# A change to a kernel

A Trainium2 kernel in raw Bass. Each change is traced through the code before it is run; then its result is given, and at the end why.

## The inputs

From the reference program:

~~~python
kernel_name = 'mk_vit_tower_d1_tok_img1024_r4_3bfeac'
~~~

The reference program's inputs, by name, type and shape:

~~~text
x: float32 [16, 4, 128, 256]
L0_tok_w1: float32 [32, 128]
L0_tok_b1: float32 [32]
L0_tok_w2: float32 [512, 32]
L0_tok_b2: float32 [512]
L0_attn_W_qkv: float32 [768, 256]
L0_attn_b_qkv: float32 [768]
L0_attn_W_o: float32 [256, 256]
L0_attn_b_o: float32 [256]
L0_ffn_gate_w: float32 [64, 256]
L0_ffn_gate_bias: float32 [64]
L0_ffn_eg_w: float32 [64, 128, 256]
L0_ffn_eu_w: float32 [64, 128, 256]
L0_ffn_ed_w: float32 [64, 256, 128]
L0_ffn_sg_w: float32 [256, 256]
L0_ffn_su_w: float32 [256, 256]
L0_ffn_sd_w: float32 [256, 256]
~~~

## The kernel

This version passes the check below. Parts that the changes do not touch are left out, as marked.

~~~python
import concourse.bass as bass
from concourse import mybir
from contextlib import ExitStack
F32 = mybir.dt.float32
BF16 = mybir.dt.bfloat16
I32 = mybir.dt.int32
ALU = mybir.AluOpType
ACT = mybir.ActivationFunctionType
AX = mybir.AxisListType.X
SP, PE, POOL = mybir.EngineType.SP, mybir.EngineType.PE, mybir.EngineType.Pool
SCALAR, VECTOR = mybir.EngineType.Activation, mybir.EngineType.DVE
P = 128
NB = 16
NG = 4
D = 256
KT = D // P
TOKENS = NB * P
HID = 32
HEADS, HD = 16, 16
GH = 4
NGRP = HEADS // GH
E, INTER, TOPK = 64, 128, 6
EG, TOPG = 8, 4
EPS = 1e-5
BIG = 3.0e38
# ... lines 26 to 33 stand in the diff
NT = TURNS * U
# ... lines 35 to 46 stand in the diff
def wait(eng, sem, n):
    if not isinstance(n, int) or n > 0:
        eng.wait_ge(sem, n)
# ... lines 50 to 56 stand in the diff
        def psum(name):
            return ctx.enter_context(nc.psum_tensor(name, [P, 512], F32))
        def sem(name):
            return ctx.enter_context(nc.semaphore(name))
        const_sb = sb("const_sb", [P, C_COLS])
        def c(name, rows=P):
            at, n = C_AT[name]
            return const_sb[0:rows, at:at + n]
        ident = c("ident")
        ident_b = sb("ident_b", [P, P], BF16)
        causal_b = sb("causal_b", [P, GH, P], BF16)
# ... lines 68 to 74 stand in the diff
        b2_sb = sb("b2_sb", [P, NG])
        wqkv_sb = sb("wqkv_sb", [P, KT, 3 * D])
        bqkv_sb = sb("bqkv_sb", [P, 6])
        bv_wide = sb("bv_wide", [P, KT, P])
        wo_sb = sb("wo_sb", [P, KT, D])
# ... lines 80 to 92 left out
        h_all = sb("h_all", [P, NB, D])
# ... lines 94 to 104 left out
        prob = sb("prob", [P, 2, GH, P])
        probt = sb("probt", [P, 2, GH, P])
        ot_sb = sb("ot_sb", [P, NGRP, P])
# ... lines 108 to 114 stand in the diff
        gmx = sb("gmx", [P, EG + TOPG])
        gmx8 = sb("gmx8", [P, 8])
# ... lines 117 to 119 left out
        top8 = sb("top8", [P, 8])
        topr = sb("topr", [P, E + 2])
# ... lines 122 to 128 stand in the diff
        wraw = sb("wraw", [P, TOPK])
        wjunk = sb("wjunk", [P, TOPK, E])
        slot_ix = sb("slot_ix", [P, 2, TOPK], I32)
# ... lines 132 to 143 stand in the diff
        slot_i = sb("slot_i", [1, NTAB + U], I32)
# ... lines 145 to 163 stand in the diff
        s = {}
        def S(name):
            if name not in s:
                s[name] = sem(name)
            return s[name]
        weights_in = {name: S(f"{name}_in") for name in ("w1", "b1", "w2", "b2", "wqkv", "bqkv", "wo", "bo", "gbias",
# ... lines 170 to 176 stand in the diff
                     "prob_transposed", "probt_ready", "pv_done", "ot_ready", "ot_turned", "c2_chain", "o_ready",
                     "o_transposed", "ont_ready", "bias_added", "proj_done", "ln_chain", "x2_ready",
# ... lines 179 to 200 stand in the diff
                step(b, b % 2)
            with eng.Fori(2, 6) as i:
                for par in range(2):
                    step(2 * i + par, par)
# ... lines 205 to 212 left out
        def tile_loop(eng, engine, step, first, drain):
            for t in range(first, U):
                step(0, t, t, False)
            last = eng.value_load(last_turn[0:1, 0:1], min_val=0, max_val=TURNS - 1)
            with eng.Fori(1, TURNS) as i:
                with eng.If(i < last + 1):
                    for q in range(U):
                        step(i, q, U * i + q, False)
            for q in range(drain):
                step(last + 1, q, U * last + (U + q), True)
            return last
        def loaded(src, engine, most):
            why = "the table's making bounds it for any counts"
            _, vals = nc.values_load_multi_w_load_instructions(src, engines=[engine], min_val=0, max_val=max(most),
# ... lines 227 to 236 stand in the diff
                sp.dma_start(x_sb[:, j, :, :], x[j].rearrange("g c d -> c g d")).then_inc(x_in[j], 16)
                if j == 0:
# ... lines 239 to 242 left out
            sp.dma_start(const_sb[:], const).then_inc(const_in, 16)
# ... lines 244 to 246 left out
            sp.dma_start(bo_sb[:], bo.to_broadcast([P, D])).then_inc(weights_in["bo"], 16)
            for j in range(1, 4):
                sp.dma_start(x_sb[:, 4 * j:4 * j + 4, :, :].rearrange("p b g d -> p (b g) d"),
                             x[4 * j:4 * j + 4].rearrange("b g c d -> c (b g) d")).then_inc(x_in[3 + j], 16)
            sp.dma_start(gbias_sb[:], gbias.to_broadcast([P, E])).then_inc(weights_in["gbias"], 16)
            sp.dma_start(gate_sb[:], gate).then_inc(weights_in["gate"], 16)
# ... lines 253 to 271 stand in the diff
            def load_tile(i, q, t, tail):
                u, uq = t + 1, (q + 1) % U
                at, slot, ex, fresh = loaded(tab_i[0:1, ds(u, 1), :].rearrange("p a b -> p (a b)"), SP,
                                             (SLOTS, RING - 1, E - 1, 1))
# ... lines 276 to 296 stand in the diff
                v, a, d = b + 1, b + 2, b - 3
                if has(v):
                    pool.wait_ge(S("ln1_done"), v + 1)
                    hb = h_all[:, ds(v, 1), :].rearrange("p a d -> p (a d)")
                    nc.gpsimd.tensor_tensor(hb, hb, bo_sb[:], ALU.add).then_inc(S("bias_added"), 1)
                if has(d):
                    pool.wait_ge(S("row_ready"), d + 1)
                    pool.sem_inc(S("pool_step"), 1)
                    for k in range(TOPK):
# ... lines 306 to 312 stand in the diff
                    for m in range(2):
                        nc.gpsimd.tensor_tensor(
                            kmask[:, par, 8 * m:8 * m + 8, :],
                            kt[:, par, m, :].unsqueeze(1).to_broadcast([P, 8, P]),
# ... lines 317 to 333 stand in the diff
            def sum_image(b):
                act.wait_ge(x_in[min(b, 3 + b // 4)], 16)
                if summed[0]:
                    act.wait_ge(S("sum_act"), summed[0])
                summed[0] += 1
                nc.scalar.activation(junk, x_sb[:, b, :, :].rearrange("p g d -> p (g d)"), ACT.Identity,
                                     accum_out=xsum[:, b:b + 1]).then_inc(S("sum_act"), 1)
            def mixing_tanh(part):
                lo, hi = PARTS[part]
                act.wait_ge(S("tok_hid"), 2 * part + 1)
                nc.scalar.activation(gel[:, 3, lo:hi], gel[:, 2, lo:hi], ACT.Tanh, scale=0.7978845608028654).then_inc(
                    S("tok_tanh"), 1)
            def mixing_exp(part):
                lo, hi = PARTS[part]
                act.wait_ge(S("tok_shift"), part + 1)
# ... lines 349 to 354 left out
            def shared_tanh(j):
                for m in range(2):
                    act.wait_ge(S("gu_done"), 4 * j + m + 1)
                    wait(act, S("sh_chain"), 2 * (j - 1) + m + 1)
                    nc.scalar.activation(sth[:, m, :], psG[m][:], ACT.Tanh, scale=0.5).then_inc(S("gu_tanh"), 1)
            def step(b, par):
                a, v, cc, d, q = b + 2, b + 1, b - 1, b - 2, 1 - par
# ... lines 362 to 366 left out
                def exp(img, g):
# ... lines 368 to 370 left out
                    for j in range(GH):
                        last = nc.scalar.activation(prob[:, sp, j, :], psS[sp][:, j * P:(j + 1) * P], ACT.Exp,
                                                    bias=nmax[:, sp, j:j + 1], scale=HD ** -0.5)
                    last.then_inc(S("exp_done"), 1)
                def turn(g):
# ... lines 376 to 439 left out
                if isinstance(b, int) and b == 0:
                    mixing_tanh(1)
# ... lines 442 to 453 stand in the diff
                u = t + 1
                if not tail:
                    act.wait_ge(S("xt_done"), u + 1)
                    wait(act, S("up_done"), u - 1)
                    nc.scalar.copy(xt[:, (q + 1) % 2].rearrange("p a k -> p (a k)"),
                                   psT[(q + 1) % 2][:, 0:D]).then_inc(S("xt_ready"), 1)
                if has(t, 0, NT) and not tail:
                    act.wait_ge(S("up_done"), t + 1)
                    wait(act, S("h_ready"), t - 1)
                    nc.scalar.activation(silu[:, q % 2, :], psS[q % 2][:, 0:INTER], ACT.Silu).then_inc(
                        S("silu_done"), 1)
                if has(t - 1, 0, NT):
                    act.wait_ge(S("h_turned"), t)
# ... lines 467 to 477 stand in the diff
            def link(ins, chain, base, count):
                count[0] += 1
                ins.then_inc(S(chain), 1)
                dve.wait_ge(S(chain), base + count[0])
            def start(chain):
# ... lines 483 to 490 stand in the diff
            nc.vector.memset(nt_f[:, 0:1], 1.0)
            nc.vector.memset(tabf[:, 0:1], -1.0)
# ... lines 493 to 495 left out
            def sum_image(b):
                dve.wait_ge(x_in[min(b, 3 + b // 4)], 16)
                nc.vector.reduce_sum(xsum[:, b:b + 1], x_sb[:, b, :, :].rearrange("p g d -> p (g d)"),
                                     axis=AX).then_inc(S("sum_dve"), 1)
            def lk(ins):
                link(ins, "tok_chain", 0, tok)
            def hidden(part):
                lo, hi = PARTS[part]
                n, at = hi - lo, psC if part else psA
                dve.wait_ge(weights_in["b1"], 16)
                dve.wait_ge(S("tok_h"), part + 1)
# ... lines 507 to 510 left out
                nc.vector.tensor_tensor(g[2], g[0], g[1], ALU.mult).then_inc(S("tok_hid"), 1)
# ... lines 512 to 515 left out
                        nc.vector.tensor_copy(causal_b[:, k, :], c("causal"))
                    nc.vector.tensor_copy(before_b[:], c("before"))
                    nc.vector.tensor_copy(upto_b[:], c("upto", E)).then_inc(S("consts_ready"), 1)
# ... lines 519 to 524 left out
            def weights(part):
                lo, hi = PARTS[part]
                n, at = hi - lo, psC if part else psA
# ... lines 528 to 546 left out
            def image(t, img):
                return t[:, ds(img, 1), :].rearrange("p a d -> p (a d)")
# ... lines 549 to 560 left out
            def root(k, lo, hi, base):
                v, y, r, z = (rs[:, n, lo:hi] for n in range(4))
                dve.wait_ge(S("ln_chain"), base + k)
                def done(ins):
                    ins.then_inc(S("ln_chain"), 1)
# ... lines 566 to 587 left out
            def apply(src, dst, which):
                return nc.vector.tensor_scalar(dst, src, mv[:, which, 0:1], rs[:, 1, which:which + 1],
                                               ALU.subtract, ALU.mult)
# ... lines 591 to 613 left out
            def route(d, q, k):
# ... lines 615 to 625 left out
                def done(ins):
                    ins.then_inc(S("g_chain"), 1)
                if k == 1:
                    done(nc.vector.tensor_reduce(gmx[:, 0:EG], score[:].rearrange("p (g e) -> p g e", g=EG),
                                                 axis=AX, op=ALU.max))
# ... lines 631 to 644 left out
                elif k == 8:
                    nc.vector.tensor_scalar(sel_b[:, q, :], topr[:, 0:E], -BIG, None, ALU.is_equal).then_inc(
                        S("sel_ready"), 1)
                    done(nc.vector.reduce_sum(tsum[:], top8[:, 2:8], axis=AX))
                elif k == 9:
                    done(nc.vector.tensor_scalar(tsum[:], tsum[:], 1e-8, None, ALU.add))
# ... lines 651 to 658 stand in the diff
                if k == 0:
# ... lines 660 to 666 stand in the diff
                    nc.vector.tensor_tensor(key[:], key0[:], sel_b[:, q, :], ALU.mult).then_inc(S("d_chain"), 1)
                elif k == 2:
                    dve.wait_ge(S("d_chain"), 2)
                    nc.vector.max(key8[:], key[:]).then_inc(S("d_chain"), 1)
# ... lines 671 to 677 stand in the diff
                            out=wjunk[:, n, :], in0=key[:], scalar=key8[:, n:n + 1], in1=masked[:, q, 0:E],
# ... lines 679 to 686 stand in the diff
                    nc.vector.scalar_tensor_tensor(out=sth[:, m, :], in0=sth[:, m, :], scalar=1.0, in1=psG[m][:],
                                                   op0=ALU.add, op1=ALU.mult).then_inc(S("sh_mul"), 1)
            def shared_mul(j):
                for m in range(2):
# ... lines 691 to 693 left out
                    nc.vector.scalar_tensor_tensor(out=sht[:, j % 2, m, :], in0=sth[:, m, :], scalar=0.5,
                                                   in1=psU[m][:], op0=ALU.mult, op1=ALU.mult).then_inc(
                        S("sh_chain"), 1)
            def shared_out(j):
                for n in range(4):
                    hb = h_all[:, 4 * j + n, :]
                    dve.wait_ge(S("shared_done"), 4 * j + n + 1)
                    nc.vector.tensor_tensor(hb, hb, psD[n % 2][:, 0:D], ALU.add).then_inc(S("h2_ready"), 1)
            def step(b, par):
                a, v, cc, d, e, q = b + 3, b + 1, b - 1, b - 2, b - 3, 1 - par
# ... lines 704 to 777 left out
                at = ln[0]
                for w in range(lo, hi):
                    dve.wait_ge(S("ln_chain"), at)
                    norm_step(nc.vector.bn_aggr(mv[:, w, :], st[:, w, :]))
                at = ln[0]
# ... lines 783 to 791 left out
                if has(a):
                    dve.wait_ge(S("ln_chain"), at + ROOT + 1)
                    wait(dve, S("xn_transposed"), a - 1)
                    apply(image(h_all, a), xn[:, q, :], 0).then_inc(S("ln1_done"), 1)
# ... lines 796 to 802 stand in the diff
                    shared_gate(0)
                    shared_mul(0)
                if isinstance(b, int) and b == NB + 2:
                    shared_out(0)
            dve.wait_ge(weights_in["bqkv"], 16)
            nc.vector.tensor_copy(bv_wide[:], bqkv_sb[:, 4:6].unsqueeze(2).to_broadcast([P, KT, P])).then_inc(
                S("bv_spread"), 1)
            for n in range(2):
# ... lines 811 to 813 left out
                dve.wait_ge(S("mix_chain"), NG)
                nc.vector.bn_stats(st[:, n, :], image(h_all, n)).then_inc(S("ln_chain"), 1)
# ... lines 816 to 820 left out
            for n in range(2):
                dve.wait_ge(S("ln_chain"), 4 + ROOT + 1)
                apply(image(h_all, n), xn[:, n, :], n).then_inc(S("ln1_done"), 1)
            dve.wait_ge(weights_in["bo"], 16)
            dve.wait_ge(S("bv_projected"), 1)
            nc.vector.tensor_tensor(bo_sb[:], bo_sb[:], psC[:, 0:D], ALU.add).then_inc(S("bias_joined"), 1)
            image_loop(dve, step, -1, NB + 2)
            tn = [0]
# ... lines 829 to 841 stand in the diff
            nc.vector.tensor_scalar(past[:], c("tile", E), cum[:, 0:1], None, ALU.is_ge).then_inc(S("t_rows"), 1)
            dve.wait_ge(S("t_past"), 1)
# ... lines 844 to 854 stand in the diff
            lt(nc.vector.tensor_copy(tabf[:, 1:NTAB + 1], rank))
            nc.vector.tensor_single_scalar(tab_i[:, :, 1], rank_i[:], RING - 1, ALU.bitwise_and)
            lt(nc.vector.tensor_single_scalar(slot_i[:, 2:NTAB + 2], rank_i[:], RING - 1, ALU.bitwise_and))
            nc.vector.tensor_tensor(tab_i[:, :, 3], tabf[:, 1:NTAB + 1], tabf[:, 0:NTAB],
                                    ALU.not_equal).then_inc(S("tab_ready"), 1)
            lt(nc.vector.tensor_scalar(live[:], psX[0:1, 0:NTAB:U][:, 0:TURNS + 1], float(E), None, ALU.is_lt))
            lt(nc.vector.reduce_sum(live[:, 0:1], live[:, 0:TURNS], axis=AX))
            nc.vector.tensor_scalar(last_turn[:], live[:, 0:1], -1.0, None, ALU.add).then_inc(S("tab_ready"), 1)
            nc.vector.tensor_copy(turn_slots[:, :, 0:U],
                                  slot_i[:, 0:(TURNS + 1) * U].rearrange("p (t u) -> p t u", u=U))
# ... lines 865 to 874 stand in the diff
                shared_mul(j)
                shared_out(j)
# ... lines 877 to 910 stand in the diff
                return nc.tensor.matmul(*a, **k)
            def both(dst, lhs, rhs):
                for k in range(KT):
                    last = mm(dst, lhs(k), rhs(k), start=k == 0, stop=k == KT - 1)
                return last
            def mixing_in(part):
                lo, hi = PARTS[part]
                n, at = hi - lo, psC if part else psA
# ... lines 919 to 921 left out
                mm(at[0:HID, 0:n], w1_sb[:], xsum[:, lo:hi], start=True, stop=True).then_inc(S("tok_h"), 1)
            def mixing_out(part):
                lo, hi = PARTS[part]
                n, at = hi - lo, psC if part else psA
                pe.wait_ge(weights_in["w2"], 16)
                pe.wait_ge(S("tok_hid"), 2 * part + 2)
                for g in range(NG):
                    last = mm(at[:, g * n:(g + 1) * n], w2_sb[:, g, :], gel[:, 4, lo:hi], start=True, stop=True)
                last.then_inc(S("tok_w"), 1)
# ... lines 931 to 953 left out
            FIRST_CHUNK = {(NB, 1): 0, (NB, 3): 1, (NB + 1, 1): 2, (NB + 1, 2): 3, (NB + 2, 1): 4}
            def shared_between(b, k):
                part = FIRST_CHUNK.get((b, k)) if isinstance(b, int) else None
# ... lines 957 to 960 left out
            def step(b, par):
                a, v, cc, d, e, q = b + 2, b + 1, b - 1, b - 2, b - 3, 1 - par
# ... lines 963 to 975 left out
                def turn(g):
# ... lines 977 to 979 left out
                    for j in range(GH):
                        last = nc.tensor.transpose(psT[sp][:, j * P:(j + 1) * P], prob[:, sp, j, :], ident)
                    last.then_inc(S("prob_transposed"), 1)
                def pv(g):
# ... lines 984 to 988 left out
                    for j in range(GH):
                        last = mm(psO[32 * j:32 * j + 32, g * P:(g + 1) * P], vaug[:, par, GH * g + j, :],
                                  probt[:, sp, j, :], start=True, stop=True)
                    last.then_inc(S("pv_done"), 1)
                def two(dst, src, done):
                    for k in range(KT):
                        last = nc.tensor.transpose(dst[:, k * P:(k + 1) * P], src[:, k * P:(k + 1) * P], ident)
                    last.then_inc(S(done), 1)
                def project(which):
                    for m in which:
                        last = both(psA[:, m * P:(m + 1) * P], lambda k: wqkv_sb[:, k, m * P:(m + 1) * P],
                                    lambda k: xnt[:, par, k, :])
                    last.then_inc(S("qk_done"), 1)
                if has(b):
                    turn(0)
# ... lines 1004 to 1010 stand in the diff
                    for g in range(NGRP):
                        last = nc.tensor.transpose(psX[:, g * P:(g + 1) * P], ot_sb[:, g, :], ident)
                    last.then_inc(S("ot_turned"), 1)
# ... lines 1014 to 1020 left out
                if has(b):
                    turn(1)
                    scores(b, 3, par)
                shared_between(b, 0)
# ... lines 1025 to 1031 stand in the diff
                    two(psA, xn[:, par, :], "xn_transposed")
                if has(cc):
                    pe.wait_ge(S("o_ready"), cc + 1)
# ... lines 1035 to 1043 left out
                if has(d):
                    pe.wait_ge(S("x2t_ready"), 2 * d + 2)
                    both(psX[:, 0:E], lambda k: x2t[:, k, :], lambda k: gate_sb[:, k, :]).then_inc(
# ... lines 1047 to 1049 left out
                if has(cc):
                    pe.wait_ge(S("ont_ready"), cc + 1)
                    wait(pe, S("x2_ready"), cc)
                    both(psC[:, D:2 * D], lambda k: ont[:, k, :], lambda k: wo_sb[:, k, :]).then_inc(
# ... lines 1054 to 1069 left out
                    project((0, 1))
                if isinstance(b, int) and b == 0:
# ... lines 1072 to 1091 stand in the diff
                        shared_down(j)
# ... lines 1093 to 1099 stand in the diff
                u = t + 1
                if not tail:
                    uq = (q + 1) % U
                    pe.wait_ge(xt_in[uq], 16 * (i + (q + 1) // U) + 16)
                    wait(pe, S("xt_ready"), u - 1)
                    for k in range(KT):
                        last = nc.tensor.transpose(psT[uq % 2][:, k * P:(k + 1) * P],
                                                   xring[:, uq, k * P:(k + 1) * P], ident)
                    last.then_inc(S("xt_done"), 1)
# ... lines 1109 to 1111 left out
                if has(t, 0, NT) and not tail:
                    pe.wait_ge(S("xt_ready"), t + 1)
                    pe.wait_ge(w_in[q], 16 * i + 16)
                    wait(pe, S("h_ready"), t - 1)
                    both(psS[q % 2][:, 0:2 * INTER], lambda k: xt[:, q % 2, k, :],
                         lambda k: wring[:, ds(slots[q + 2], 1), k * 2 * INTER:(k + 1) * 2 * INTER]).then_inc(
# ... lines 1118 to 1123 left out
                    nc.tensor.transpose(ps[4 + vq][:, 0:P], hm[:, vq, :], ident).then_inc(S("h_turned"), 1)
                v = t - 2
                if has(v, 0, NT):
                    vq = q % 2
                    pe.wait_ge(S("ht_ready"), v + 1)
                    wait(pe, S("y_ready"), v - 1)
                    mm(ps[6 + vq][:, 0:D], ht[:, vq, :], wring[:, ds(slots[q], 1), KT * 2 * INTER:WCOLS],
                       start=True, stop=True).then_inc(S("down_done"), 1)
# ... lines 1132 to 1134 left out
def kernel(x, L0_tok_w1, L0_tok_b1, L0_tok_w2, L0_tok_b2, L0_attn_W_qkv, L0_attn_b_qkv, L0_attn_W_o, L0_attn_b_o,
# ... lines 1136 to 1144 left out
    def put(name, v):
        at, n = C_AT[name]
        const[:, at:at + n] = v
    p = np.arange(P)
    put("ident", np.eye(P))
# ... lines 1150 to 1164 stand in the diff
    bqkv = np.asarray(L0_attn_b_qkv)
    arrays = dict(
        x=np.asarray(x), w1t=np.ascontiguousarray(np.asarray(L0_tok_w1).T), b1=np.asarray(L0_tok_b1)[:, None],
        w2t=np.ascontiguousarray(np.asarray(L0_tok_w2).reshape(P, NG, HID).transpose(2, 1, 0)),
# ... lines 1169 to 1181 left out
~~~

## The check

Each version is built for the chip and then run in the instruction-level simulator with its race detector on. The run must end, and the outputs must be finite and agree with the reference within bounds. A version can fail by a data race, a semaphore race, a deadlock, NaN or inf, wrong values, a read of memory that it has not written, or a refusal by the build. The simulator fills memory that was never written with NaN and refuses most reads of bytes that still belong to an earlier tile.

## Change 1, to the kernel above

~~~diff
--- before.py
+++ after.py
@@ -26,8 +26,8 @@
 NEG = -1.0e30
 REGION = TOKENS + P
 SLOTS = E * REGION
-ROW = D + 2 * TOPK + 1
-W_AT, S_AT, ID_AT = D, D + TOPK, D + 2 * TOPK
+ROW = D + 2
+W_AT, TO_AT = D, D + 1
 NTILES = (TOKENS * TOPK - E) // P + E
 U = 12
 TURNS = -(-NTILES // U)
@@ -35,12 +35,13 @@
 SLOTS_AT = -(-(U + 2) // 4) * 4
 NTAB = NT + 2
 RING = 8
-NACC = 3
+NY = 4
+NFIN = 10
 WCOLS = KT * 2 * INTER + D
 _at = 0
 C_AT = {}
-for _name, _n in (("ident", P), ("causal", P), ("before", P), ("head", 8), ("ebase", E), ("ids", NB),
-                  ("pad", ROW), ("upto", E), ("tile", NTAB), ("part", 1)):
+for _name, _n in (("ident", P), ("causal", P), ("before", P), ("head", 8), ("ebase", E),
+                  ("dest", NB * TOPK), ("pad", ROW), ("upto", E), ("tile", NTAB)):
     C_AT[_name] = (_at, _n)
     _at += _n
 C_COLS = _at
@@ -50,7 +51,7 @@
 def build(nc, x, w1t, b1, w2t, b2, wqkv, bqkv, wo, bo, gate, gbias, sgu, sd, wexp, const, out):
     ds = bass.ds
     slots_dram = nc.dram_tensor("slot_rows", (SLOTS + P, ROW), F32, kind="Internal").ap()
-    acc_dram = [nc.dram_tensor(f"acc{a}", (TOKENS + P, D), F32, kind="Internal").ap() for a in range(NACC)]
+    y_dram = nc.dram_tensor("y_rows", (P + TOKENS * TOPK, D), F32, kind="Internal").ap()
     with ExitStack() as ctx:
         def sb(name, shape, dt=F32):
             return ctx.enter_context(nc.sbuf_tensor(name, shape, dt))
@@ -68,7 +69,6 @@
         before_b = sb("before_b", [P, P], BF16)
         ones_b = sb("ones_b", [P, P], BF16)
         upto_b = sb("upto_b", [E, E], BF16)
-        ones_f = sb("ones_f", [P, P])
         w1_sb = sb("w1_sb", [P, HID])
         b1_sb = sb("b1_sb", [HID, 1])
         w2_sb = sb("w2_sb", [HID, NG, P])
@@ -108,7 +108,7 @@
         rden = sb("rden", [P, HEADS])
         o_sb = sb("o_sb", [P, D])
         ont = sb("ont", [P, KT, P])
-        row = sb("row", [P, 2, ROW])
+        row = sb("row", [P, 2, TOPK, ROW])
         x2t = sb("x2t", [P, KT, P])
         gth = sb("gth", [P, E])
         score = sb("score", [P, E])
@@ -122,7 +122,7 @@
         tsum = sb("tsum", [P, 1])
         tinv = sb("tinv", [P, 2])
         sel_b = sb("sel_b", [P, 2, E], BF16)
-        selsum = sb("selsum", [P, E], BF16)
+        selsum = sb("selsum", [P, E + 1], BF16)
         key0 = sb("key0", [P, E])
         key = sb("key", [P, E])
         key8 = sb("key8", [P, 8])
@@ -132,12 +132,13 @@
         late = x_sb[:, :, 2:4, :].rearrange("p b g d -> p b (g d)")
         sth, sht = late[:, 0:2, :], late[:, 2:6, :].rearrange("p (t m) n -> p t m n", t=2)
         cnt_i = sb("cnt_i", [E, 2], I32)
-        nt_f = sb("nt_f", [E, 3])
+        n_f = sb("n_f", [E, 1])
+        n_first = sb("n_first", [1, 1])
+        nt_f = sb("nt_f", [E, 4])
         nt_b = sb("nt_b", [E, 1], BF16)
         cum = sb("cum", [E, 1])
         past = sb("past", [E, NTAB])
-        pad_ix = sb("pad_ix", [1, E], I32)
-        tab = sb("tab", [1, 4, NTAB])
+        tab = sb("tab", [1, 5, NTAB])
         tabf = sb("tabf", [1, NTAB + 1])
         tab_i = sb("tab_i", [1, NTAB, 4], I32)
         rank_i = sb("rank_i", [1, NTAB], I32)
@@ -145,19 +146,15 @@
         turn_slots = sb("turn_slots", [1, TURNS + 1, SLOTS_AT], I32)
         live = sb("live", [1, TURNS + 1])
         last_turn = sb("last_turn", [1, 1], I32)
-        myslot = sb("myslot", [P, NTAB])
         wring = sb("wring", [P, RING, WCOLS])
         free = kmask[:].rearrange("p t h k -> p (t h k)")
         xring = free[:, 0:U * ROW].rearrange("p (r n) -> p r n", n=ROW)
-        y = free[:, U * ROW:U * ROW + NACC * D].rearrange("p (a n) -> p a n", n=D)
+        y = sb("y", [P, NY, D])
         spare = wring[:].rearrange("p r n -> p (r n)")
-        junk, zeros = spare[:, 0:NG * D], spare[:, NG * D:NG * D + 1024]
+        junk = spare[:, 0:NG * D]
         flat = x_sb[:].rearrange("p b g d -> p (b g d)")
         xt = prob[:, :, 0:KT, :]
         silu, hm, ht = probt[:, :, 0, :], probt[:, :, 1, :], probt[:, :, 2, :]
-        wtile = sb("wtile", [P, U, 1])
-        token_ix = sb("token_ix", [P, U, 1], I32)
-        wtj = sb("wtj", [P, U, TOPK])
         ps = [psum(f"ps{i}") for i in range(8)]
         psS, psT, psO, psA, psX, psC = ps[0:2], ps[2:4], ps[4], ps[5], ps[6], ps[7]
         psG, psU, psD = ps[0:2], ps[2:4], ps[4:6]
@@ -170,7 +167,7 @@
                                                          "gate", "sgu", "sd")}
         const_in = S("const_in")
         x_in = [S(f"x_in{i}") for i in range(7)]
-        for name in ("consts_ready", "zeros_ready", "sum_act", "sum_dve", "tok_chain", "tok_hid", "tok_tanh",
+        for name in ("consts_ready", "sum_act", "sum_dve", "tok_chain", "tok_hid", "tok_tanh",
                      "tok_h", "bv_spread", "bv_projected", "bias_joined", "tok_w", "tok_shift", "tok_exp",
                      "mix_chain", "ln1_done", "xn_transposed", "xnt_ready", "qk_done", "q_ready", "k_ready",
                      "kmask_ready", "v_done", "v_ready", "scores_done", "max_done", "nmax_ready", "exp_done",
@@ -179,22 +176,19 @@
                      "x2_transposed", "x2t_ready", "gate_done", "gate_tanh", "g_chain", "score_read", "sel_ready",
                      "pos_done", "key_read", "d_chain", "pool_step", "gu_done", "gu_tanh", "sh_chain", "sh_mul",
                      "shared_done", "h2_ready", "row_ready", "t_chain", "t_count", "t_cum", "t_past", "t_rows",
-                     "t_rowf", "t_bcast", "tab_ready", "pad_ready", "myslot_ready", "xt_done", "xt_ready",
-                     "up_done", "silu_done", "h_ready", "h_turned", "ht_ready", "down_done", "wt_done", "y_ready",
-                     "fin_chain", "fin_ready"):
+                     "tab_ready", "xt_done", "xt_ready",
+                     "up_done", "silu_done", "h_ready", "h_turned", "ht_ready", "down_done", "y_ready",
+                     "fin_sum", "fin_ready"):
             S(name)
         scattered = [S(f"scattered{i}") for i in range(2)]
-        acc_zero = S("acc_zero")
-        padded = [S(f"padded{k}") for k in range(2)]
+        padded = S("padded")
         w_in = [S(f"w_in{q}") for q in range(U)]
         xt_in = [S(f"xt_in{q}") for q in range(U)]
-        added = [S(f"added{a}") for a in range(NACC)]
+        y_out = [S(f"y_out{a}") for a in range(NY)]
         stored = S("stored")
-        FIN = 2
-        CH = FIN * D
-        fin_in = [S(f"fin_in{j}") for j in range(NB // FIN)]
-        NCH = TOKENS * D // P // CH
-        fin_sb = flat[:, 0:NACC * TOKENS * D // P].rearrange("p (i a n) -> p i a n", a=NACC, n=CH)
+        fin_in = [S(f"fin_in{j}") for j in range(NFIN)]
+        fin_sb = flat[:, 0:NFIN * TOPK * D].rearrange("p (i k n) -> p i k n", k=TOPK, n=D)
+        fin_sum = sb("fin_sum", [P, 2, D])
         block = ctx.enter_context(nc.Block())
         def image_loop(eng, step, first, last):
             for b in range(first, 4):
@@ -227,10 +221,6 @@
                                                                skip_runtime_bounds_check_because=why)
             return [nc.s_assert_within(v, 0, m, skip_runtime_bounds_check_because=why)
                     for v, m in zip(vals, most)]
-        SP_PADS = 36
-        def pad_rows(eng, engine, e):
-            for at in loaded(pad_ix[0:1, e:e + 4], engine, (SLOTS - P,) * 4):
-                eng.dma_start(slots_dram[ds(at, P), :], c("pad")).then_inc(padded[engine == SCALAR], 16)
         @block.sync
         def _(sp):
             for j in range(4):
@@ -253,19 +243,10 @@
             sp.dma_start(sgu_sb[:], sgu).then_inc(weights_in["sgu"], 16)
             sp.dma_start(sd_sb[:], sd).then_inc(weights_in["sd"], 16)
             sp.wait_ge(const_in, 16)
-            sp.wait_ge(S("zeros_ready"), 1)
-            for a in range(NACC):
-                for j in range(4):
-                    sp.dma_start(acc_dram[a][j * 512:(j + 1) * 512, :].rearrange("(p n) d -> p (n d)", p=P),
-                                 zeros).then_inc(acc_zero, 16)
-                sp.dma_start(acc_dram[a][TOKENS:TOKENS + P, :], zeros[:, 0:D]).then_inc(acc_zero, 16)
-            sp.dma_start(slots_dram[SLOTS:SLOTS + P, :], c("pad")).then_inc(acc_zero, 16)
-            sp.wait_ge(S("pad_ready"), 1)
-            for e in range(0, SP_PADS, 4):
-                pad_rows(sp, SP, e)
-            sp.wait_ge(padded[0], 16 * SP_PADS)
-            sp.wait_ge(padded[1], 16 * (E - SP_PADS))
-            sp.wait_ge(acc_zero, 16 * (NACC * 5 + 1))
+            sp.dma_start(slots_dram[0:SLOTS, :].rearrange("(e r) n -> r e n", e=E)[0:P],
+                         c("pad").unsqueeze(1).to_broadcast([P, E, ROW])).then_inc(padded, 16)
+            sp.dma_start(slots_dram[SLOTS:SLOTS + P, :], c("pad")).then_inc(padded, 16)
+            sp.wait_ge(padded, 32)
             for par in range(2):
                 sp.wait_ge(scattered[par], 16 * TOPK * NB // 2)
             sp.wait_ge(S("tab_ready"), TABLES)
@@ -276,21 +257,20 @@
                 wait(sp, S("down_done"), u - RING + 1)
                 sp.dma_start(wring[:, ds(slot, 1), :], wexp[ds(ex, 1)].rearrange("a p d -> p a d"),
                              cond=fresh).then_inc(w_in[uq], 16)
-                wait(sp, S("wt_done"), u - U + 1)
+                wait(sp, y_out[uq % NY], 16 * (U // NY * (i + (q + 1) // U - 1) + uq // NY + 1))
                 sp.dma_start(xring[:, uq, :], slots_dram[ds(at, P), :]).then_inc(xt_in[uq], 16)
             last = tile_loop(sp, SP, load_tile, -1, 0)
             sp.wait_ge(xt_in[0], 16 * last + 32)
             sp.wait_ge(w_in[0], 16 * last + 32)
-            for a in range(NACC):
-                sp.wait_ge(added[a], 16 * (U // NACC) * last + 16 * (U // NACC))
-            for j in range(NCH):
-                for a in range(NACC):
-                    sp.dma_start(fin_sb[:, j, a, :].rearrange("p (n d) -> p n d", d=D),
-                                 acc_dram[a][j * FIN * P:(j + 1) * FIN * P, :].rearrange(
-                                     "(n p) d -> p n d", p=P)).then_inc(fin_in[j], 16)
+            for a in range(NY):
+                sp.wait_ge(y_out[a], 16 * (U // NY) * last + 16 * (U // NY))
+            for b in range(NB):
+                wait(sp, S("fin_sum"), b - NFIN + 1)
+                sp.dma_start(fin_sb[:, b % NFIN, :, :].rearrange("p k d -> p (k d)"),
+                             y_dram[P + b * P * TOPK:P + (b + 1) * P * TOPK, :].rearrange(
+                                 "(p k) d -> p (k d)", k=TOPK)).then_inc(fin_in[b % NFIN], 16)
         @block.gpsimd
         def _(pool):
-            nc.gpsimd.memset(zeros, 0.0).then_inc(S("zeros_ready"), 1)
             pool.wait_ge(const_in, 16)
             pool.wait_ge(S("bias_joined"), 1)
             def step(b, par):
@@ -306,7 +286,7 @@
                         nc.gpsimd.indirect_dma_start(
                             out=slots_dram,
                             out_offset=bass.IndirectOffsetOnAxis(ap=slot_ix[:, 1 - par, k:k + 1], axis=0),
-                            in_=row[:, 1 - par, :], in_offset=None).then_inc(scattered[1 - par], 16)
+                            in_=row[:, 1 - par, k, :], in_offset=None).then_inc(scattered[1 - par], 16)
                 if has(a):
                     pool.wait_ge(S("k_ready"), 2 * a + 2)
                     wait(pool, S("scores_done"), NGRP * (a - 1))
@@ -317,17 +297,22 @@
                             c("head").unsqueeze(2).to_broadcast([P, 8, P]), ALU.mult).then_inc(S("kmask_ready"), 1)
             image_loop(pool, step, -2, NB + 2)
             pool.wait_ge(S("tab_ready"), TABLES)
-            def add_tile(i, q, t, tail):
-                a = q % NACC
-                turn = U // NACC * i + q // NACC
+            def scatter_tile(i, q, t, tail):
+                a = q % NY
+                turn = U // NY * i + q // NY
                 pool.wait_ge(S("y_ready"), t + 1)
-                wait(pool, added[a], 16 * turn)
+                wait(pool, y_out[a], 16 * turn)
                 pool.sem_inc(S("pool_step"), 1)
                 nc.gpsimd.indirect_dma_start(
-                    out=acc_dram[a],
-                    out_offset=bass.IndirectOffsetOnAxis(ap=token_ix[:, q, :], axis=0),
-                    in_=y[:, a, :], in_offset=None, compute_op=ALU.add).then_inc(added[a], 16)
-            tile_loop(pool, POOL, add_tile, 0, 0)
+                    out=y_dram,
+                    out_offset=bass.IndirectOffsetOnAxis(ap=xring[:, q, TO_AT:TO_AT + 1].bitcast(I32), axis=0),
+                    in_=y[:, a, :], in_offset=None).then_inc(y_out[a], 16)
+            tile_loop(pool, POOL, scatter_tile, 0, 0)
+            for b in range(NB):
+                pool.wait_ge(S("fin_sum"), b + 1)
+                pool.wait_ge(S("h2_ready"), b + 1)
+                nc.gpsimd.tensor_tensor(h_all[:, b, :], h_all[:, b, :], fin_sum[:, b % 2, :], ALU.add).then_inc(
+                    S("fin_ready"), 1)
         @block.scalar
         def _(act):
             summed = [0]
@@ -442,12 +427,8 @@
                 if isinstance(b, int) and b == NB + 1:
                     shared_tanh(0)
             image_loop(act, step, -2, NB + 1)
-            act.wait_ge(S("pad_ready"), 1)
-            for e in range(SP_PADS, E, 4):
-                pad_rows(act, SCALAR, e)
-                if e in (E - 24, E - 16):
-                    shared_tanh(1 if e == E - 24 else 2)
-            shared_tanh(3)
+            for j in range(1, 4):
+                shared_tanh(j)
             act.wait_ge(S("tab_ready"), TABLES)
             nc.scalar.activation(silu[:, 0, :], silu[:, 1, :], ACT.Silu)
             def tile_step(i, q, t, tail):
@@ -467,11 +448,10 @@
                     wait(act, S("down_done"), t - 2)
                     nc.scalar.copy(ht[:, (q + 1) % 2, :], ps[4 + (q + 1) % 2][:, 0:P]).then_inc(S("ht_ready"), 1)
             tile_loop(act, SCALAR, tile_step, -1, 1)
-            for j in range(NCH):
-                act.wait_ge(S("fin_ready"), j + 1)
-                act.dma_start(out[j * FIN * P:(j + 1) * FIN * P, :].rearrange("(n p) d -> p n d", p=P),
-                              fin_sb[:, j, 0, :].rearrange("p (n d) -> p n d", d=D)).then_inc(stored, 16)
-            act.wait_ge(stored, 16 * NCH)
+            for b in range(NB):
+                act.wait_ge(S("fin_ready"), b + 1)
+                act.dma_start(out[b * P:(b + 1) * P, :], h_all[:, b, :]).then_inc(stored, 16)
+            act.wait_ge(stored, 16 * NB)
         @block.vector
         def _(dve):
             tok = [0]
@@ -483,8 +463,8 @@
                 dve.sem_clear(S(chain))
                 return [0]
             nc.vector.memset(ones_b[:], 1.0)
-            nc.vector.memset(ones_f[:], 1.0)
-            nc.vector.memset(selsum[:], 0.0)
+            nc.vector.memset(selsum[:, 0:E], 0.0)
+            nc.vector.memset(selsum[:, E:E + 1], 512.0)
             nc.vector.memset(gmx[:, EG:], BIG)
             nc.vector.memset(masked[:, :, E:], BIG)
             nc.vector.memset(vaug[:, :, :, HD + 1:], 0.0)
@@ -651,8 +631,10 @@
                 elif k == 10:
                     done(nc.vector.reciprocal(tinv[:, q:q + 1], tsum[:]))
                 elif k == 11:
-                    done(nc.vector.tensor_copy(row[:, q, ID_AT:ID_AT + 1].bitcast(I32),
-                                               c("ids")[:, ds(d, 1)].bitcast(I32)))
+                    at = C_AT["dest"][0]
+                    done(nc.vector.tensor_copy(
+                        row[:, q, :, TO_AT:TO_AT + 1].rearrange("p k o -> p (k o)").bitcast(I32),
+                        const_sb[:, ds(at + TOPK * d, TOPK)].bitcast(I32)))
                 elif k == ROUTE:
                     pass
             def place(d, q, k):
@@ -660,7 +642,7 @@
                     dve.sem_clear(S("d_chain"))
                     dve.wait_ge(S("pos_done"), d + 1)
                     nc.vector.tensor_tensor(key0[:], psC[:, 0:E], c("ebase"), ALU.add).then_inc(S("key_read"), 1)
-                    nc.vector.tensor_tensor(selsum[:], selsum[:], sel_b[:, q, :], ALU.add).then_inc(
+                    nc.vector.tensor_tensor(selsum[:, 0:E], selsum[:, 0:E], sel_b[:, q, :], ALU.add).then_inc(
                         S("d_chain"), 1)
                 elif k == 1:
                     dve.wait_ge(S("key_read"), d + 1)
@@ -671,7 +653,6 @@
                 elif k == 3:
                     dve.wait_ge(S("d_chain"), 3)
                     nc.vector.tensor_scalar(slot_ix[:, q, :], key8[:, 0:TOPK], 1.0, None, ALU.subtract)
-                    nc.vector.tensor_scalar(row[:, q, S_AT:S_AT + TOPK], key8[:, 0:TOPK], 1.0, None, ALU.subtract)
                 elif k == 4:
                     for n in range(TOPK):
                         nc.vector.scalar_tensor_tensor(
@@ -679,8 +660,8 @@
                             op0=ALU.is_equal, op1=ALU.mult, accum_out=wraw[:, n:n + 1]).then_inc(S("d_chain"), 1)
                 elif k == 5:
                     dve.wait_ge(S("d_chain"), 3 + TOPK)
-                    nc.vector.tensor_scalar(row[:, q, W_AT:W_AT + TOPK], wraw[:], tinv[:, q:q + 1], None,
-                                            ALU.mult).then_inc(S("row_ready"), 1)
+                    nc.vector.tensor_scalar(row[:, q, :, W_AT:W_AT + 1].rearrange("p k o -> p (k o)"), wraw[:],
+                                            tinv[:, q:q + 1], None, ALU.mult).then_inc(S("row_ready"), 1)
             def shared_gate(j):
                 for m in range(2):
                     dve.wait_ge(S("gu_tanh"), 2 * j + m + 1)
@@ -796,7 +777,7 @@
                 if has(cc):
                     dve.wait_ge(S("ln_chain"), at + ROOT + 1)
                     wait(dve, scattered[q], 8 * TOPK * (cc - q))
-                    apply(image(h_all, cc), row[:, q, 0:D], 1).then_inc(S("x2_ready"), 1)
+                    apply(image(h_all, cc).unsqueeze(1).to_broadcast([P, TOPK, D]), row[:, q, :, 0:D], 1).then_inc(S("x2_ready"), 1)
                 if isinstance(b, int) and b == 0:
                     gelu(1)
                 if isinstance(b, int) and b == NB + 1:
@@ -829,13 +810,13 @@
             def lt(ins):
                 link(ins, "t_chain", 0, tn)
             dve.wait_ge(S("t_count"), 1)
+            nc.vector.tensor_copy(n_f[:], psX[0:E, 0:1])
+            nc.vector.tensor_copy(n_first[:], psX[0:1, E:E + 1])
             lt(nc.vector.tensor_scalar(cnt_i[:, 0:1], psX[0:E, 0:1], float(P - 1), None, ALU.add))
             lt(nc.vector.tensor_single_scalar(cnt_i[:, 1:2], cnt_i[:, 0:1], 7, ALU.arith_shift_right))
             lt(nc.vector.tensor_copy(nt_f[:, 1:2], cnt_i[:, 1:2]))
             nc.vector.tensor_scalar(nt_f[:, 2:3], nt_f[:, 1:2], 0.0, None, ALU.is_gt)
-            lt(nc.vector.scalar_tensor_tensor(out=tab[:, 0, 0:E], in0=psX[0:1, E:2 * E], scalar=-1.0,
-                                              in1=c("ebase", 1), op0=ALU.add, op1=ALU.add))
-            nc.vector.tensor_copy(pad_ix[:], tab[:, 0, 0:E]).then_inc(S("pad_ready"), 1)
+            nc.vector.tensor_tensor(nt_f[:, 3:4], psX[0:E, 1:2], n_f[:], ALU.subtract)
             nc.vector.tensor_copy(nt_b[:], nt_f[:, 1:2]).then_inc(S("t_rows"), 1)
             dve.wait_ge(S("t_cum"), 1)
             lt(nc.vector.tensor_copy(cum[:], psX[0:E, 0:1]))
@@ -844,11 +825,11 @@
             ex, before, rank = (psX[0:1, k * NTAB:(k + 1) * NTAB] for k in range(3))
             lt(nc.vector.tensor_tensor(tab[:, 1, :], c("tile", 1), before, ALU.subtract))
             lt(nc.vector.tensor_scalar(tab[:, 1, :], tab[:, 1, :], float(P), None, ALU.mult))
-            lt(nc.vector.scalar_tensor_tensor(out=tab[:, 2, :], in0=ex, scalar=float(REGION), in1=tab[:, 1, :],
+            lt(nc.vector.scalar_tensor_tensor(out=tab[:, 4, :], in0=psC[0:1, 0:NTAB], scalar=n_first[:, 0:1],
+                                              in1=tab[:, 1, :], op0=ALU.add, op1=ALU.subtract))
+            lt(nc.vector.scalar_tensor_tensor(out=tab[:, 2, :], in0=ex, scalar=float(REGION), in1=tab[:, 4, :],
                                               op0=ALU.mult, op1=ALU.add))
-            nc.vector.tensor_scalar(tab[:, 3, :], tab[:, 2, :], float(SLOTS), None, ALU.min).then_inc(
-                S("t_rowf"), 1)
-            dve.wait_ge(S("t_rowf"), 1)
+            lt(nc.vector.tensor_scalar(tab[:, 3, :], tab[:, 2, :], float(SLOTS), None, ALU.min))
             nc.vector.tensor_copy(tab_i[:, :, 0], tab[:, 3, :]).then_inc(S("tab_ready"), 1)
             nc.vector.tensor_scalar(tab_i[:, :, 2], ex, float(E - 1), None, ALU.min).then_inc(S("tab_ready"), 1)
             lt(nc.vector.tensor_copy(rank_i[:], rank))
@@ -865,10 +846,6 @@
             nc.vector.tensor_copy(turn_slots[:, 0:TURNS, U:U + 2],
                                   slot_i[:, U:(TURNS + 1) * U].rearrange("p (t u) -> p t u", u=U)[:, :, 0:2]
                                   ).then_inc(S("tab_ready"), 1)
-            dve.wait_ge(S("t_bcast"), 1)
-            nc.vector.tensor_scalar(myslot[:], psC[:, 0:NTAB], c("part"), None, ALU.add).then_inc(
-                S("myslot_ready"), 1)
-            dve.wait_ge(S("myslot_ready"), 1)
             dve.wait_ge(S("tab_ready"), TABLES)
             for j in range(1, 4):
                 shared_gate(j)
@@ -877,34 +854,24 @@
             def tile_step(i, q, t, tail):
                 if not tail:
                     dve.wait_ge(xt_in[q], 16 * i + 16)
-                    wait(dve, S("y_ready"), t - U + 1)
-                    nc.vector.tensor_copy(token_ix[:, q, :], xring[:, q, ID_AT:ID_AT + 1].bitcast(I32))
-                    nc.vector.scalar_tensor_tensor(
-                        out=wtj[:, q, :], in0=xring[:, q, S_AT:S_AT + TOPK], scalar=myslot[:, ds(t, 1)],
-                        in1=xring[:, q, W_AT:W_AT + TOPK], op0=ALU.is_equal, op1=ALU.mult,
-                        accum_out=wtile[:, q, :]).then_inc(S("wt_done"), 1)
                     dve.wait_ge(S("silu_done"), t + 1)
                     wait(dve, S("h_turned"), t - 1)
                     nc.vector.tensor_tensor(hm[:, q % 2, :], silu[:, q % 2, :], psS[q % 2][:, INTER:2 * INTER],
                                             ALU.mult).then_inc(S("h_ready"), 1)
-                v, a = t - 2, (q - 2) % NACC
+                v, a = t - 2, (q - 2) % NY
                 if has(v, 0, NT):
                     dve.wait_ge(S("down_done"), t - 1)
-                    dve.wait_ge(S("wt_done"), t - 1)
-                    turn = U // NACC * i + (q - 2) // NACC
-                    wait(dve, added[a], 16 * turn)
-                    nc.vector.tensor_scalar(y[:, a, :], ps[6 + q % 2][:, 0:D], wtile[:, (q - 2) % U, :], None,
+                    turn = U // NY * i + (q - 2) // NY
+                    wait(dve, y_out[a], 16 * turn)
+                    nc.vector.tensor_scalar(y[:, a, :], ps[6 + q % 2][:, 0:D],
+                                            xring[:, (q - 2) % U, W_AT:W_AT + 1], None,
                                             ALU.mult).then_inc(S("y_ready"), 1)
             tile_loop(dve, VECTOR, tile_step, 0, 2)
-            for j in range(NCH):
-                dve.wait_ge(fin_in[j], 16 * NACC)
-                f = [fin_sb[:, j, a, :] for a in range(NACC)]
-                rest = h_all[:, FIN * j:FIN * j + FIN, :].rearrange("p b d -> p (b d)")
-                dve.wait_ge(S("h2_ready"), FIN * (j + 1))
-                nc.vector.tensor_tensor(f[0], f[0], f[1], ALU.add).then_inc(S("fin_chain"), 1)
-                nc.vector.tensor_tensor(f[2], f[2], rest, ALU.add).then_inc(S("fin_chain"), 1)
-                dve.wait_ge(S("fin_chain"), 2 * j + 2)
-                nc.vector.tensor_tensor(f[0], f[0], f[2], ALU.add).then_inc(S("fin_ready"), 1)
+            for b in range(NB):
+                dve.wait_ge(fin_in[b % NFIN], 16 * (b // NFIN) + 16)
+                wait(dve, S("fin_ready"), b - 1)
+                nc.vector.tensor_reduce(fin_sum[:, b % 2, :], fin_sb[:, b % NFIN, :, :].rearrange("p k d -> p d k"),
+                                        axis=AX, op=ALU.add).then_inc(S("fin_sum"), 1)
         @block.tensor
         def _(pe):
             def mm(*a, **k):
@@ -1004,7 +971,7 @@
                 if has(e):
                     pe.wait_ge(S("sel_ready"), e + 1)
                     mm(psC[:, 0:E], before_b[:], sel_b[:, q, :], start=True, stop=False)
-                    mm(psC[:, 0:E], ones_b[:], selsum[:], start=False, stop=True).then_inc(S("pos_done"), 1)
+                    mm(psC[:, 0:E], ones_b[:], selsum[:, 0:E], start=False, stop=True).then_inc(S("pos_done"), 1)
                 if has(cc):
                     pe.wait_ge(S("ot_ready"), cc + 1)
                     wait(pe, S("gate_tanh"), cc - 1)
@@ -1025,7 +992,7 @@
                 if has(d):
                     pe.wait_ge(S("x2_ready"), d + 1)
                     wait(pe, S("o_ready"), cc + 1 if not isinstance(cc, int) else min(cc + 1, NB))
-                    two(psX, row[:, par, :], "x2_transposed")
+                    two(psX, row[:, par, 0, :], "x2_transposed")
                 if has(a):
                     pe.wait_ge(S("ln1_done"), a + 1)
                     wait(pe, S("v_ready"), a)
@@ -1072,20 +1039,19 @@
                     mixing_out(1)
             image_loop(pe, step, -2, NB + 2)
             pe.wait_ge(S("row_ready"), NB)
-            mm(psX[0:E, 0:1], selsum[:], ones_b[:, 0:1], start=True, stop=True)
-            mm(psX[0:1, E:2 * E], ones_b[:, 0:1], selsum[:], start=True, stop=True).then_inc(S("t_count"), 1)
+            mm(psX[0:E, 0:1], selsum[:, 0:E], ones_b[:, 0:1], start=True, stop=True)
+            mm(psX[0:E, 1:2], selsum[:, 1:E + 1], ones_b[:, 0:1], start=True, stop=True)
+            mm(psX[0:1, E:2 * E], ones_b[:, 0:1], selsum[:, 0:E], start=True, stop=True).then_inc(S("t_count"), 1)
             shared_up(1, 0)
             pe.wait_ge(S("t_rows"), 1)
             mm(psX[0:E, 0:1], upto_b[:], nt_b[:], start=True, stop=True).then_inc(S("t_cum"), 1)
             shared_up(1, 1)
             pe.wait_ge(S("t_rows"), 2)
             for k in range(3):
-                last = mm(psX[0:1, k * NTAB:(k + 1) * NTAB], nt_f[:, k:k + 1], past[:], start=True, stop=True)
-            last.then_inc(S("t_past"), 1)
+                mm(psX[0:1, k * NTAB:(k + 1) * NTAB], nt_f[:, k:k + 1], past[:], start=True, stop=True)
+            mm(psC[0:1, 0:NTAB], nt_f[:, 3:4], past[:], start=True, stop=True).then_inc(S("t_past"), 1)
             shared_up(1, 2)
             shared_up(1, 3)
-            pe.wait_ge(S("t_rowf"), 1)
-            mm(psC[:, 0:NTAB], ones_f[0:1, :], tab[:, 3, :], start=True, stop=True).then_inc(S("t_bcast"), 1)
             for j in range(1, 4):
                 for m in range(4):
                     if m == 2:
@@ -1093,7 +1059,6 @@
                     if j < 3:
                         shared_up(j + 1, m)
             pe.wait_ge(S("tab_ready"), TABLES)
-            pe.wait_ge(S("myslot_ready"), 1)
             pe.wait_ge(S("h2_ready"), 16)
             slots = []
             def tile_step(i, q, t, tail):
@@ -1150,15 +1115,14 @@
     put("causal", np.where(p[None, :] > p[:, None], NEG, 0.0))
     put("before", p[:, None] < p[None, :])
     put("head", p[:, None] // HD == np.arange(8)[None, :])
-    put("ebase", np.arange(E)[None, :] * REGION + 1)
-    put("ids", (np.arange(NB)[None, :] * P + p[:, None]).astype(np.int32).view(np.float32))
+    put("ebase", np.arange(E)[None, :] * REGION + P + 1)
+    at = (np.arange(NB)[None, :, None] * P + p[:, None, None]) * TOPK + np.arange(TOPK)
     pad = np.zeros((P, ROW), np.float32)
-    pad[:, S_AT:S_AT + TOPK] = -1.0
-    pad[:, ID_AT] = (TOKENS + p).astype(np.int32).view(np.float32)
+    pad[:, TO_AT] = p.astype(np.int32).view(np.float32)
     put("pad", pad)
+    put("dest", (P + at).astype(np.int32).reshape(P, NB * TOPK).view(np.float32))
     put("upto", p[:, None] <= np.arange(E)[None, :])
     put("tile", np.arange(NTAB)[None, :])
-    put("part", p[:, None])
     eg, eu, ed = (np.asarray(w) for w in (L0_ffn_eg_w, L0_ffn_eu_w, L0_ffn_ed_w))
     up = np.stack([eg, eu], 1).reshape(E, 2 * INTER, KT, P).transpose(0, 3, 2, 1).reshape(E, P, KT * 2 * INTER)
     wexp = np.ascontiguousarray(np.concatenate([up, ed.transpose(0, 2, 1)], 2))
~~~

### Trace

1. Hunks in order.
- Constants: `ROW` 269→258, `TO_AT` added, `NY = 4`, `NFIN = 10`; `dest` replaces `ids`, `part` goes.
- DRAM: three accumulators become one `y_dram` of P + 12288 rows.
- SBUF: `row` gains a TOPK axis, `selsum` a column, `y` leaves `kmask`; `n_f`, `n_first`, `fin_sum` are new; `ones_f`, `myslot`, `wtile`, `token_ix`, `wtj`, `pad_ix` go.
- Semaphores: `y_out[4]`, `fin_sum`, a single `padded`; several names go.
- SP: pads written early, new wait in `load_tile`, new final loads.
- Pool: scatter without accumulate, final adds.
- Activation: no pads, output from `h_all`.
- Vector: row fill, table arithmetic, tile step, final reduce.
- PE: one extra count matmul, one extra table matmul into `psC`.
- Host: `ebase` shifted by P, new `pad` and `dest`.

2. Slot layout. `ebase` is e*2176+129 and `slot_ix` subtracts 1, so expert e's position p lands at row e*2176+128+p, at most e*2176+2175. Pads fill rows 0..127 of each region: `"(e r) n -> r e n"` followed by `[0:P]` takes r = 0..127 for all 64 regions. Scatters and pads touch disjoint rows, so the missing order between them is harmless.

3. Tile starts. `selsum[:, 1:E+1]` times ones gives n of the next expert, and for e = 63 gives 128*512 = 65536. 512 is exact in bf16. `nt_f[:, 3:4]` is therefore n[e+1]-n[e]. Summed over `past` it telescopes to n[ex]-n[0], and `n_first` restores n[0] from `psX[0:1, E:E+1]`. `tab[:, 4]` is then n - 128j. With n = 192: j = 0 starts at 192 and reads rows 192..319, whose last is 128+191; j = 1 starts at 64, with pads 64..127 and data 128..191. All 192 rows are covered once. For ex = 64 the value is at least 64*2176 + 65536 - 128*170 > SLOTS, so the minimum yields SLOTS, the spare pad block.

4. PSUM in that arithmetic. Three matmuls with `start=True` go to `psX` at different columns. The Trainium skill's PSUM page says such a start clears bits and not data; no group accumulates across them, so column 0 survives. PE overwrites `psX[0:E, 0:1]` only after `t_rows` 1, which follows the reads of columns 0, 1 and E on Vector. `psC` is written after `row_ready` reached NB, past the last `key0` read. The tile loop reuses `ps[7]` only after `tab_ready`, which follows the `tab[:, 4]` read. One PSUM tensor input per Vector instruction holds: `nt_f[:, 3:4]` pairs `psX` with `n_f` in SBUF.

5. Same-engine order. Are `n_f` and `n_first` stale when read? Three `lt` instructions with waits stand between on a strict FIFO engine. `tab[:, 1]` and `tab[:, 4]` are each closed by `lt`; `tab[:, 3]` is now too, replacing the `t_rowf` wait. PE's `t_bcast` and `myslot_ready` waits left with their producers, and the `pad_ready` wait on Activation left with its increment.

6. Row fill. `apply` writes six copies from a broadcast [P, 6, 256] source into `row[:, q, :, 0:D]` after `scattered[q]` reaches its old count. `TO_AT` gets `dest` as int32 values below 12416, exact through fp32. `W_AT` gets `wraw*tinv` with stride 258. The scatter sends `row[:, 1-par, k, :]`, 258 wide, matching `slots_dram`. The transpose reads copy 0. All 258 columns are written before `row_ready`.

7. Ring reuse. `xring` takes 12*258 = 3096 of 4096 floats in `kmask`. Load u = 12 (i = 0, q = 11) waits `y_out[0]` ≥ 16*(3*0+0+1) = 16, tile 0's scatter. Load 13 (i = 1, q = 0) waits `y_out[1]` ≥ 16. Load 16 waits `y_out[0]` ≥ 32, tile 4. Scatter 4 itself waits `y_out[0]` ≥ 16, so two scatters never share a count in flight. That scatter follows `y_ready`, which follows the transposes and the weight read, so no reader of the slot remains.

8. Vector tile step. At t = 2: v = 0, a = 0, turn = 0, no wait. At t = 6: v = 4, turn 1, waits `y_out[0]` ≥ 16. At i = 1, q = 0: v = 10, a = 2, turn 3 + (-1) = 2, waits 32, which is tiles 2 and 6. `xring[:, 10]` still holds tile 10, because load 22 waits for scatter 10. The drain uses i = last+1, consistent with the same formula.

9. Destination overlap. Can two scatters in flight write the same `y_dram` row? Real rows are unique per (token, k). Pad rows point to 0..127, distinct within one tile. Across tiles they repeat: tile t with pads 64..127 and tile t+2 likewise may both be in flight, since scatter t+2 waits only for t-2. The DMA page says two DMAs through one engine are not ordered. So these writes are unordered. Both carry zeros: pad x is 0 and pad weight is 0, and rows 0..127 are never read, since the final load starts at P. The values cannot suffer; whether the detector resolves indirect destinations row by row is not printed. It evidently does not take whole tensors, because the six scatters per image into `slots_dram`, and SP's pad writes there, were unordered in the passing version. This stays open as a possible race report.

10. Deadlock. Scatter t needs `y_ready` t+1; Vector's y for v needs scatter v-4; load u needs scatter u-12 and `down_done` u-7. Each points backwards, so the pipe moves. `shared_tanh(1..3)` on Activation needs `gu_done` and `sh_chain`, neither tied to pads.

11. Final part. SP waits each `y_out[a]` at 48*last+48, all scatters. `fin_sb` uses 10*1536 = 15360 of 16384 floats. b = 10 waits `fin_sum` ≥ 1, then fills buffer 0; Vector waits `fin_in[0]` ≥ 32. Reduce b waits `fin_ready` ≥ b-1, that is Pool finished b-2, the last user of `fin_sum[:, b % 2]`. Pool waits `fin_sum` b+1 and `h2_ready` b+1, all SBUF operands. b = 15 is stored after `fin_ready` 16, then `stored` 256. Every (token, k) row was scattered, so no unwritten row is read.

12. Space and names. Growth is roughly 15 KiB per partition, mostly `row` and `y`; declarations are left out, so no total can be formed. Tensor `fin_sum` and semaphore `fin_sum` share a string; nothing printed shows one namespace for both.

13. Weighing. Arithmetic, counts, ring reuse and ending all close. The riskiest new access is the scatter into `y_dram`: `wait(pool, y_out[a], 16 * turn)` leaves only identical zero writes to unread trash rows unordered. A race report there is the main way to fail; a space refusal comes well behind. The forecast is a narrow pass.

Verdict before the run: it passes the check (chance of passing: 60 in 100).

### Result

The version failed with a data race.

~~~text
RaceCondition: Single-core race (core 0)
WRITE(y_rows) without proper synchronization with prior op WRITE(y_rows) that updates y_out2 to 96, but this WRITE only waited on y_out2 >= 80. Both are SDMA packets (numbered per (queue, engine) ring, over the whole run, in the order their producers registered them): prior is packet #118 on SWDGE queue 0 (qPoolDynamic) engine 0; current is packet #119 on SWDGE queue 0 (qPoolDynamic) engine 0: same ring (engine 0), but no packet from #118 up to (not including) #119 carries DMB or WB, and a bit on the later packet itself orders nothing before it. Remedy: DMB or WB on the earlier packet (or one  [cut]
Prior Instruction I-1567 :  PL DMACopy out=[dt.float32@y_rows_set:[[256, 12416], [1, 256]]] in=[dt.float32@y_set+512:[[1024, 128], [1, 256]], dt.int32@kmask_set+2837:[[4096, 128], [1, 1]], R[Pool_last_index_1565]] queue=qPoolDynamic mode=Copy oob_is_err=True cce_op=AluOpType.bypass single_packet=False ant_dge_precooked=False  update:S[y_out2]+=16
Current Instruction I-1575 :  PL DMACopy out=[dt.float32@y_rows_set:[[256, 12416], [1, 256]]] in=[dt.float32@y_set+768:[[1024, 128], [1, 256]], dt.int32@kmask_set+3095:[[4096, 128], [1, 1]], R[Pool_last_index_1573]] queue=qPoolDynamic mode=Copy oob_is_err=True cce_op=AluOpType.bypass single_packet=False ant_dge_precooked=False  update:S[y_out3]+=16
~~~

## Trying a fix

Step 9 found this fault. Columns 2837 and 3095 of `kmask` are `TO_AT` for q = 10 and 11, and `y_out2` reaching 96 dates the pair to tiles 22 and 23. A repair must give each `y` buffer its own trash rows, tail tiles included.

~~~diff
--- before.py
+++ after.py
@@ -42,5 +42,5 @@
 C_AT = {}
 for _name, _n in (("ident", P), ("causal", P), ("before", P), ("head", 8), ("ebase", E),
-                  ("dest", NB * TOPK), ("pad", ROW), ("upto", E), ("tile", NTAB)):
+                  ("dest", NB * TOPK), ("pad", ROW), ("upto", E), ("tile", NTAB), ("trash", NY)):
     C_AT[_name] = (_at, _n)
     _at += _n
@@ -52,5 +52,5 @@
     ds = bass.ds
     slots_dram = nc.dram_tensor("slot_rows", (SLOTS + P, ROW), F32, kind="Internal").ap()
-    y_dram = nc.dram_tensor("y_rows", (P + TOKENS * TOPK, D), F32, kind="Internal").ap()
+    y_dram = nc.dram_tensor("y_rows", (NY * P + TOKENS * TOPK, D), F32, kind="Internal").ap()
     with ExitStack() as ctx:
         def sb(name, shape, dt=F32):
@@ -151,4 +151,5 @@
         xring = free[:, 0:U * ROW].rearrange("p (r n) -> p r n", n=ROW)
         y = sb("y", [P, NY, D])
+        to_ix = sb("to_ix", [P, NY], I32)
         spare = wring[:].rearrange("p r n -> p (r n)")
         junk = spare[:, 0:NG * D]
@@ -268,5 +269,5 @@
                 wait(sp, S("fin_sum"), b - NFIN + 1)
                 sp.dma_start(fin_sb[:, b % NFIN, :, :].rearrange("p k d -> p (k d)"),
-                             y_dram[P + b * P * TOPK:P + (b + 1) * P * TOPK, :].rearrange(
+                             y_dram[NY * P + b * P * TOPK:NY * P + (b + 1) * P * TOPK, :].rearrange(
                                  "(p k) d -> p (k d)", k=TOPK)).then_inc(fin_in[b % NFIN], 16)
         @block.gpsimd
@@ -306,5 +307,5 @@
                 nc.gpsimd.indirect_dma_start(
                     out=y_dram,
-                    out_offset=bass.IndirectOffsetOnAxis(ap=xring[:, q, TO_AT:TO_AT + 1].bitcast(I32), axis=0),
+                    out_offset=bass.IndirectOffsetOnAxis(ap=to_ix[:, a:a + 1], axis=0),
                     in_=y[:, a, :], in_offset=None).then_inc(y_out[a], 16)
             tile_loop(pool, POOL, scatter_tile, 0, 0)
@@ -634,6 +635,6 @@
                     at = C_AT["dest"][0]
                     done(nc.vector.tensor_copy(
-                        row[:, q, :, TO_AT:TO_AT + 1].rearrange("p k o -> p (k o)").bitcast(I32),
-                        const_sb[:, ds(at + TOPK * d, TOPK)].bitcast(I32)))
+                        row[:, q, :, TO_AT:TO_AT + 1].rearrange("p k o -> p (k o)"),
+                        const_sb[:, ds(at + TOPK * d, TOPK)]))
                 elif k == ROUTE:
                     pass
@@ -864,4 +865,6 @@
                     turn = U // NY * i + (q - 2) // NY
                     wait(dve, y_out[a], 16 * turn)
+                    nc.vector.tensor_scalar(to_ix[:, a:a + 1], xring[:, (q - 2) % U, TO_AT:TO_AT + 1],
+                                            c("trash")[:, a:a + 1], None, ALU.max)
                     nc.vector.tensor_scalar(y[:, a, :], ps[6 + q % 2][:, 0:D],
                                             xring[:, (q - 2) % U, W_AT:W_AT + 1], None,
@@ -1119,9 +1122,9 @@
     at = (np.arange(NB)[None, :, None] * P + p[:, None, None]) * TOPK + np.arange(TOPK)
     pad = np.zeros((P, ROW), np.float32)
-    pad[:, TO_AT] = p.astype(np.int32).view(np.float32)
     put("pad", pad)
-    put("dest", (P + at).astype(np.int32).reshape(P, NB * TOPK).view(np.float32))
+    put("dest", (NY * P + at).reshape(P, NB * TOPK))
     put("upto", p[:, None] <= np.arange(E)[None, :])
     put("tile", np.arange(NTAB)[None, :])
+    put("trash", np.arange(NY)[None, :] * P + p[:, None])
     eg, eu, ed = (np.asarray(w) for w in (L0_ffn_eg_w, L0_ffn_eu_w, L0_ffn_ed_w))
     up = np.stack([eg, eu], 1).reshape(E, 2 * INTER, KT, P).transpose(0, 3, 2, 1).reshape(E, P, KT * 2 * INTER)
~~~

Pads now carry 0, so the maximum gives trash row 128*a + p; real rows start at 512 and stay unchanged. Only tiles of one buffer repeat a trash row, and `y_out[a]` orders those. The same wait guards `to_ix`, and `y_ready` publishes it. Indices below 12800 are exact in fp32. New SBUF is 16 bytes plus four constant columns. A fault hidden in the final part is the main remaining risk. Chance of passing: 80 in 100.

The patched version passed the check.

The passing run confirms step 9's rows as the fault; it was not run on a chip. The patch cures it, tail tiles included, with no added wait: all four `y` buffers stay in flight. It costs one Vector instruction per tile and 384 rows of `y_dram`. "A repair must give each `y` buffer its own trash rows" is too strong: a wait on the previous tile's `y_out` would order the writes as well. No hunk was tested alone.

## Why change 1 failed

Before the change each `acc_dram[a]` was a separate tensor, its scatters ordered by `wait(pool, added[a], 16 * turn)`.

On a chip the colliding rows 0..127 are never read: the final load starts at `P + b * P * TOPK`. The code settles that only the checker objects.

The trace in hindsight. Step 9 found the pair's kind, then let "The values cannot suffer" weigh against a check that lists a data race as a failure by itself. Its own inference that the detector "evidently does not take whole tensors" pointed the other way: if rows are resolved, shared rows are reported. Step 13 named it the main way to fail and still forecast a pass.

The printed code showed more. Every partly filled tile sends row 127, so neighbouring last tiles suffice; and all tiles past the last expert read the one block at `SLOTS`, so two in flight collide on all 128 rows. The patched version's maximum with `trash` covers both kinds.

In the passing kernel the pad destinations `TOKENS + p` repeated too, but in three accumulators. Step 1 listed their merging into one `y_dram` without following what it did to the order.

Step 5 misplaces one wait: the `t_bcast` wait stood on Vector, and the waits PE lost were on `t_rowf` and `myslot_ready`; nothing follows from it.

To carry over. When several scatter targets, each ordered by its own semaphore, are merged into one tensor, list the destination rows of padding and of surplus tiles too, and require an order between any two scatters in flight that share one. Rows that nobody reads still count as a race for this check.
